# Gated cross-attention followed by a routed mixture-of-experts feed-forward layer

A Trainium2 kernel in raw Bass, and a series of changes to it. Each change is traced through the code, then its result is given.

The kernel first runs cross-attention over 16 tiles of 128 tokens: the tensor engine projects, transposes and multiplies into the PSUM tensors `pS`, `pT`, `pA` and `pB`, while the scalar and vector engines evacuate them and gpsimd handles biases and normalisation factors. The finished rows, with their statistics, are stored to `scratch` in four groups of four tiles. In the second phase up to 23 expert slots are worked off: gpsimd gathers each slot's rows into one of six `zin` buffers, the tensor, scalar and vector engines run the expert's two layers, and gpsimd scatters the result from one of two `yo` buffers to the output. Every engine has its own instruction stream. Counting semaphores order the streams: one per event name in `g`, and others for loads, row stores, gathers (`gsem`) and scatters (`osem`).

## The inputs

The reference program's inputs, by name, type and shape:

~~~text
x: float32 [2, 1024, 256]
ctx_1024: float32 [2, 77, 256]
mask_BxS2_bf0: bool [2, 77]
g_xattn: float32 [1]
g_ffn: float32 [1]
L0_xattn_wq: float32 [256, 256]
L0_xattn_bq: float32 [256]
L0_xattn_wk: float32 [256, 256]
L0_xattn_bk: float32 [256]
L0_xattn_wv: float32 [256, 256]
L0_xattn_bv: float32 [256]
L0_xattn_wo: float32 [256, 256]
L0_xattn_bo: float32 [256]
L0_ffn_Wr: float32 [256, 8]
L0_ffn_br: float32 [8]
L0_ffn_ln_g: float32 [256]
L0_ffn_ln_b: float32 [256]
L0_ffn_W1: float32 [8, 256, 1024]
L0_ffn_b1: float32 [8, 1024]
L0_ffn_W2: float32 [8, 1024, 256]
L0_ffn_b2: float32 [8, 256]
~~~

## The kernel

This version passes the check below. Parts that the changes do not touch are left out, as marked.

~~~python
from contextlib import ExitStack
import concourse.bass as bass
from concourse import mybir
F32 = mybir.dt.float32
F32R = mybir.dt.float32r
BF16 = mybir.dt.bfloat16
I32 = mybir.dt.int32
U8 = mybir.dt.uint8
ALU = mybir.AluOpType
ACT = mybir.ActivationFunctionType
AX = mybir.AxisListType
B, S, D = 2, 1024, 256
H, DH = 16, 16
LK = 77
E, F = 8, 1024
T = B * S
NT = T // 128
TPB = NT // B
NS = NT + E - 1
NC = 10
HK = H * LK
PW = 260
NEG = -1.0e30
EPS = 1e-5
WARM = (6, 2, 7, 14, 9, 11, 5)
ROUND = 1.5 * 2.0 ** 30
CONST_COLS = [
# ... lines 28 to 31 left out
CONST_AT = {}
# ... lines 33 to 36 left out
CONST_W = _at
def chunk_head(c):
    return min((128 * c) // LK, H - 3)
class Count:
    def __init__(self):
        self.n = 0
    def up(self):
        self.n += 1
        return self.n
def flamingo(nc, x, ctx_in, mask, g_x, g_f, wq, bq, wk, bk, wv, bv, wo, bo,
             Wr, br, ln_g, ln_b, W1, b1, W2, b2, consts, sel, out):
    scratch = nc.dram_tensor("rows_dram", [T, PW], F32, kind="Internal").ap()
    x_rows = x.rearrange("b s d -> (b s) d")
    out_rows = out.rearrange("b s d -> (b s) d")
    with ExitStack() as ctx:
        tiles_only = ExitStack()
        def sb(name, shape, dt=F32, to=ctx):
            return to.enter_context(nc.sbuf_tensor(name, shape, dt))
        def sbt(name, shape, dt=F32):
            return sb(name, shape, dt, tiles_only)
        def sem(name):
            return ctx.enter_context(nc.semaphore(name))
# ... lines 59 to 82 left out
        VB = sbt("VB", [128, B, NC, 51])
# ... lines 84 to 93 left out
        XX = sbt("XX", [128, 4, 128])
        QT = sbt("QT", [128, 2, 128])
        mx = sbt("mx", [128, 2, H])
        Pb = sbt("Pb", [128, 2, NC * 128])
        PT = sbt("PT", [128, 2, NC, 128])
        rden = sbt("rden", [128, 2, H])
        On = sbt("On", [128, D])
        OT = sbt("OT", [128, 2, 128])
# ... lines 102 to 110 left out
        R = PTf.bitcast(BF16)[:, 0:3 * NT * 24].rearrange("p (i v s) -> p i v s", v=3, s=24)
# ... lines 112 to 126 left out
        KT = stage("W2", 2 * LK).rearrange("p (m k) -> p m k", m=2)
        CV = stage("W2", 2 * B * LK).rearrange("p (k b n) -> p k b n", k=2, b=B)
        vnat = stage("W2", B * H * 17, LK).rearrange("p (b h w) -> p b h w", b=B, w=17)
        brow = stage("W2", 128, 8)
        KI = stage("W2", B * LK).rearrange("p (b k) -> p b k", b=B)
# ... lines 132 to 138 left out
        pS = ctx.enter_context(nc.psum_tensor("pS", [128, 4, 512], F32))
        pT = ctx.enter_context(nc.psum_tensor("pT", [128, 2, 512], F32))
        pA = ctx.enter_context(nc.psum_tensor("pA", [128, 512], F32))
        pB = ctx.enter_context(nc.psum_tensor("pB", [128, 512], F32))
        LOADS = ["id", "ctx", "wk", "mr", "bq", "bk", "bv", "x0", "wq", "cst", "x1", "wv", "sel", "x2", "bm", "gx",
                 "gf", "wo", "bo", "br", "wr", "lng", "lnb", "x4", "x8", "x12", "up", "bst"]
        d = {n: sem(f"d_{n}") for n in LOADS}
        d_W1 = [sem(f"d_W1_{e_}") for e_ in range(E)]
        d_W2 = [sem(f"d_W2_{e_}") for e_ in range(E)]
        d_rows = sem("d_rows")
        d_last_rows = sem("d_last_rows")
        EVENTS = [
            "pe_ctxT", "pe_valid", "pe_wT", "pe_bq", "pe_wr", "pe_vcol", "pe_xT", "pe_x2T", "pe_K", "pe_V", "pe_VB", "pe_Q", "pe_S",
            "pe_PT", "pe_PV", "pe_OT", "pe_pr", "pe_lg", "pe_rank", "pe_ids", "pe_b1", "pe_zT", "pe_h",
            "pe_y",
            "act_ctxT", "act_wT", "act_XX", "act_X2", "act_KT", "act_Q", "act_P", "act_PT", "act_OT", "act_tg",
            "act_ge", "act_b96", "act_R0", "act_zn", "act_W1", "act_W2h", "act_h", "act_hT",
            "dve_own", "dve_ones", "dve_ones32", "dve_wr", "dve_bst", "dve_vrow", "dve_valid", "dve_CV", "dve_ck", "dve_bcol", "dve_vcol", "dve_mv1",
            "dve_xh", "dve_Kbd", "dve_bias0", "dve_Sm", "dve_V", "dve_VB", "dve_pois", "dve_On", "dve_x2", "dve_mv2",
            "dve_lg", "dve_oh", "dve_L0", "dve_gate", "dve_b96", "dve_rank", "dve_ohr", "dve_ohs",
# ... lines 159 to 193 left out
        HALVES = ((0, NT // 2), (NT // 2, NT))
        ohs_half = [R[:, i0:i1, 2, :] for i0, i1 in HALVES]
        def d_x(i):
            return d["x0"] if i == 0 else d["x1"] if i == 1 else d["x2"] if i < 4 else d[f"x{i // 4 * 4}"]
# ... lines 198 to 200 left out
        def logit_bank(i):
            return pB[:, 288:320].rearrange("p (t e) -> p t e", e=E)
# ... lines 203 to 210 left out
        def chunk_rows(c):
            return min(128, HK - 128 * c)
        tiles_only.close()
        zin = [sb(f"zin{n}", [128, PW]) for n in range(6)]
        NZ = len(zin)
# ... lines 216 to 228 left out
        def _(e):
# ... lines 230 to 234 left out
            def load_W1(x_):
                e.dma_start(W1s[:, 2048 * x_:2048 * x_ + 2048].rearrange("p (k f) -> p k f", k=2),
                            W1[x_].rearrange("(k p) f -> p k f", p=128)).then_inc(d_W1[x_], 16)
            def load_W2(x_):
                e.dma_start(W2s[:, 2048 * x_:2048 * x_ + 2048].rearrange("p (k f) -> p k f", k=8),
                            W2[x_].rearrange("(k p) f -> p k f", p=128)).then_inc(d_W2[x_], 16)
# ... lines 241 to 250 left out
            load_x(2, 4)
            e.dma_start(selv, sel[0:LK, 0:NC * 128]).then_inc(d["sel"], 16)
            e.dma_start(bmask, sel[:, NC * 128:NC * 179]).then_inc(d["bm"], 16)
            e.dma_start(bob[:, :], bo.partition_broadcast(128)).then_inc(d["bo"], 16)
            e.dma_start(brb[:, :], br.partition_broadcast(128)).then_inc(d["br"], 16)
            e.dma_start(wrs[:, :, :], Wr.rearrange("(k p) e -> p k e", p=128)).then_inc(d["wr"], 16)
            for c in range(1, 4):
                load_x(4 * c, 4 * c + 4)
            e.dma_start(upper, sel[:, NC * 179:NC * 179 + 128]).then_inc(d["up"], 16)
            e.wait_ge(g["dve_bst"], 1)
            for r in (0, 64, 96):
# ... lines 262 to 267 left out
            e.wait_ge(g["act_b96"], 15)
            e.wait_ge(g["dve_VB"], 2)
            e.wait_ge(g["dve_bcol"], 1)
            e.wait_ge(g["dve_pois"], 4)
            e.wait_ge(g["dve_bias0"], 2)
            e.wait_ge(g["pool_up"], 1)
            e.wait_ge(g["pool_Kbd"], 2)
            e.wait_ge(g["act_wT"], 4)
            for x_ in range(5, 8):
                e.wait_ge(g["dve_x2"], 2 * x_ - 2)
                load_W1(x_)
                e.wait_ge(g["dve_x2"], 2 * x_ - 1)
                load_W2(x_)
            e.wait_ge(g["pool_r2"], NT)
            e.wait_ge(g["dve_gate"], NT // 4)
            e.dma_start(scratch[T - 512:T, :].rearrange("(t p) d -> p t d", p=128), xs[:, NT - 4:NT, :]).then_inc(
                d_last_rows, 16)
        @block.gpsimd
        def _(e):
            own = Count()
            def rstd1(i):
                j = i % 4
                e.wait_ge(g["dve_mv1"], i + 1)
                e.tensor_scalar(mv1[:, j, 2:3], mv1[:, j, 1:2], EPS, None, ALU.add).then_inc(g["pool_own"], 1)
                e.wait_ge(g["pool_own"], own.up())
                e.tensor_tensor(mv1[:, j, 3:4], mv1[:, j, 2:3], mhalf[:, :], ALU.pow).then_inc(g["pool_r1"], 1)
            def x_plus_bias(i):
                e.wait_ge(g["dve_xh"], i + 1)
                e.tensor_tensor(xs[:, i, 0:D], xs[:, i, 0:D], bob[:, :], ALU.add).then_inc(g["pool_xb"], 1)
            def root2(i):
                j = i % 4
                e.wait_ge(g["dve_mv2"], i + 1)
                e.tensor_scalar(mv2[:, j, 2:3], xs[:, i, 257:258], EPS, None, ALU.add).then_inc(g["pool_own"], 1)
                e.wait_ge(g["pool_own"], own.up())
                e.tensor_tensor(r2[:, i:i + 1], mv2[:, j, 2:3], mhalf[:, :], ALU.pow).then_inc(g["pool_rp"], 1)
            def factor2(i):
                j = i % 4
                e.wait_ge(g["dve_mv2"], i + 1)
                e.tensor_scalar(mv2[:, j, 5:6], xs[:, i, 257:258], 1.0 + EPS, EPS * EPS, ALU.mult, ALU.add).then_inc(
                    g["pool_own"], 1)
                e.wait_ge(g["pool_own"], own.up())
                e.tensor_tensor(xs[:, i, 259:260], mv2[:, j, 5:6], mhalf[:, :], ALU.pow).then_inc(g["pool_r2"], 1)
            def store_rows(j):
                e.wait_ge(g["pool_r2"], 4 * j + 4)
                e.wait_ge(g["dve_gate"], j + 1)
                e.dma_start(scratch[512 * j:512 * j + 512, :].rearrange("(t p) d -> p t d", p=128),
                            xs[:, 4 * j:4 * j + 4, :]).then_inc(d_rows, 16)
            def gather(s):
                if s >= NZ:
                    e.wait_ge(g["dve_y"], s - NZ + 1)
                e.indirect_dma_start(
                    zin[s % NZ][:, :], None, scratch, bass.IndirectOffsetOnAxis(ap=idxg[:, s:s + 1], axis=0)
                ).then_inc(gsem[s % NZ], 16)
            def scatter(s):
                e.wait_ge(g["dve_y"], s + 1)
                e.indirect_dma_start(
                    out_rows, bass.IndirectOffsetOnAxis(ap=idxs[:, s:s + 1], axis=0), yo[:, s % 2, :], None,
                    bounds_check=T - 1, oob_is_err=False).then_inc(osem[s % 2], 16)
            def W2_low(s, c, r_expert):
                e.wait_ge(g["act_W2h"], 4 * s + c + 1)
                e.tensor_tensor(W2p[1][c][:, :], W2s[:, bass.ds(r_expert * 2048 + 512 * c, 512)], W2p[0][c][:, :],
                                ALU.subtract).then_inc(g["pool_W2l"], 1)
# ... lines 330 to 334 left out
            e.dma_start(bvr, bv.unsqueeze(0)).then_inc(d["bv"], 16)
            e.memset(mhalf[:, :], -0.5).then_inc(g["pool_own"], 1)
            own.up()
            rstd1(0)
# ... lines 339 to 345 left out
            for n in range(NT):
# ... lines 347 to 349 left out
                if n == 0:
                    rstd1(2)
                    e.wait_ge(d["bo"], 16)
                    e.wait_ge(g["act_tg"], 1)
                    e.tensor_scalar(bob[:, :], bob[:, :], tg[:, 0:1], None, ALU.mult).then_inc(g["pool_bo"], 1)
                    rstd1(3)
                    e.wait_ge(g["pool_bo"], 1)
# ... lines 357 to 362 left out
                if n == 3:
                    for m in range(2):
                        e.wait_ge(g["act_KT"], m + 1)
                        e.tensor_tensor(Kbd[:, 1, m, :].rearrange("p (j k) -> p j k", j=2),
                                        KT[:, m, :].unsqueeze(1).broadcast_to([128, 2, LK]), pairs,
                                        ALU.mult).then_inc(g["pool_Kbd"], 1)
                if n and n + 3 < NT:
                    rstd1(n + 3)
                if n + 2 < NT:
                    x_plus_bias(n + 2)
                if n % 4 == 0 and n >= 8:
                    store_rows(n // 4 - 2)
            y, z = NT - 2, NT - 1
            store_rows(2)
            root2(y)
            root2(z)
            factor2(y)
            factor2(z)
            r_new = {}
            e.wait_ge(g["dve_idxg"], 1)
            e.wait_ge(d_rows, 16 * (NT // 4 - 1))
            e.wait_ge(d_last_rows, 16)
            for s in range(4):
                gather(s)
            e.wait_ge(g["dve_slot"], 1)
            r0 = e.value_load(slot_e[0:1, 0:1], min_val=0, max_val=E - 1)
            e.wait_ge(d_W2[E - 1], 16)
            for x_ in range(E - 1):
                e.wait_ge(d_W2[x_], 16)
            W2_low(0, 2, r0)
            W2_low(0, 3, r0)
            r_new[1] = (e.value_load(slot_e[0:1, 1:2], min_val=0, max_val=E - 1),
                        e.value_load(slot_new[0:1, 1:2], min_val=0, max_val=1))
            used = e.value_load(slot_e[0:1, NS:NS + 1], min_val=NT, max_val=NS)
            def slot(s):
                if s:
                    r_e, new = r_new[s]
                    with e.If(new > 0):
                        W2_low(s, 2, r_e)
                        W2_low(s, 3, r_e)
                    with e.Else():
                        e.memset(ticks[2][:, s:s + 1], 0.0).then_inc(g["pool_W2l"], 2)
                    scatter(s - 1)
                if s + 2 < NS:
                    r_new[s + 2] = (e.value_load(slot_e[0:1, s + 2:s + 3], min_val=0, max_val=E - 1),
                                    e.value_load(slot_new[0:1, s + 2:s + 3], min_val=0, max_val=1))
                if s + 4 < NS:
                    gather(s + 4)
            def from_slot(s):
                with e.If(used > s):
                    slot(s)
                    if s + 1 < NS:
                        from_slot(s + 1)
                    else:
                        scatter(s)
                with e.Else():
                    scatter(s - 1)
            e.wait_ge(g["dve_idxs"], 1)
            for s in range(NT):
                slot(s)
            from_slot(NT)
        @block.scalar
        def _(e):
            def copy_xT(i):
                e.wait_ge(g["pe_xT"], i + 1)
                if i:
                    e.wait_ge(g["pe_Q"], 2 * i)
                e.activation(XX[:, 0:2, :].rearrange("p k n -> p (k n)"), pA[:, 0:256], ACT.Copy).then_inc(
                    g["act_XX"], 1)
            def copy_x2T(i):
# ... lines 433 to 443 left out
            def query(i):
                for m in range(2):
                    e.wait_ge(g["pe_Q"], 2 * i + m + 1)
                    if i:
                        e.wait_ge(g["pe_S"], i)
                    e.activation(QT[:, m, :], (pA, bank["T0"])[m][:, 0:128], ACT.Identity,
                                 bias=bqc[:, m:m + 1]).then_inc(g["act_Q"], 1)
            def exp(i, m):
                p2 = Pb[:, i % 2, 616 * m:616 * m + 616]
                e.wait_ge(g["dve_Sm"], 2 * i + m + 1)
                e.activation(p2, p2, ACT.Exp, scale=0.25).then_inc(g["act_P"], 1)
            def copy_PT(i, grp):
                bk_ = bank[("T1", "T0", "T1")[grp]]
                e.wait_ge(g["pe_PT"], 3 * i + grp + 1)
                if i >= 2:
                    e.wait_ge(g["pe_PV"], i - 1)
                if grp < 2:
                    e.activation(PT[:, i % 2, 4 * grp:4 * grp + 4, :].rearrange("p c n -> p (c n)"), bk_,
                                 ACT.Copy).then_inc(g["act_PT"], 1)
                else:
                    e.activation(PT[:, i % 2, 8, :], bk_[:, 0:128], ACT.Copy)
                    e.activation(PT[0:80, i % 2, 9, :], bk_[0:80, 128:256], ACT.Copy).then_inc(g["act_PT"], 1)
            def copy_OT(i):
                e.wait_ge(g["pe_OT"], i + 1)
                if i:
                    e.wait_ge(g["pe_pr"], i)
                e.activation(OT[:, :, :].rearrange("p k n -> p (k n)"), pA[:, 256:512],
                             ACT.Copy).then_inc(g["act_OT"], 1)
            def gate_exp(j):
                e.wait_ge(g["dve_L0"], j + 1)
                e.activation(Lb[:, j % 2, 2, :, :], Lb[:, j % 2, 0, :, :], ACT.Exp).then_inc(g["act_ge"], 1)
            def bias_high(step, c):
                r = b96_rows[step]
                if step:
                    e.wait_ge(g["dve_b96"], nth_left[step - 1, c])
                e.activation(b96[r, D * c:D * c + D], bst[r, D * c:D * c + D], ACT.Copy).then_inc(g["act_b96"], 1)
# ... lines 480 to 537 left out
            r_of = {}
            def regs(s):
                r_of[s] = (e.value_load(slot_e[0:1, s:s + 1], min_val=0, max_val=E - 1),
                           e.value_load(slot_new[0:1, s:s + 1], min_val=0, max_val=1) if s else None)
            def W1_copy(s, k, n):
                e.activation(W1c[k][n][:, :], W1s[:, bass.ds(r_of[s][0] * 2048 + 1024 * k + 512 * n, 512)],
                             ACT.Copy).then_inc(g["act_W1"], 1)
            def W2_high(s, c):
                if s:
                    e.wait_ge(g["pe_y"], 2 * (s - 1) + c // 2 + 1)
                e.activation(W2p[0][c][:, :], W2s[:, bass.ds(r_of[s][0] * 2048 + 512 * c, 512)],
                             ACT.Copy).then_inc(g["act_W2h"], 1)
            def layer_in(s):
                e.wait_ge(g["pe_zT"], s + 1)
                if s >= 2:
                    e.wait_ge(g["pe_h"], 2 * (s - 2) + 2)
                for k in range(2):
                    e.activation(znf[s % 2][:, 128 * k:128 * k + 128], pA[:, 128 * k:128 * k + 128], ACT.Identity,
                                 scale=lgc[:, k:k + 1], bias=lbc[:, k:k + 1]).then_inc(g["act_zn"], 1)
            def relu(s):
                e.wait_ge(g["pe_h"], 2 * s + 1)
                if s >= 2:
                    e.wait_ge(g["dve_hT"], 2 * (s - 2) + 1)
                for c in range(4):
                    e.activation(hA[2 * (s % 2)][:, 128 * c:128 * c + 128],
                                 pS[:, 2 * (s % 2), 128 * c:128 * c + 128], ACT.Relu,
                                 bias=b1s[:, c, s:s + 1]).then_inc(g["act_h"], 1)
            def high(s, n):
                if n == 0:
                    e.wait_ge(g["act_h"], 4 * s + 4)
                else:
                    e.wait_ge(g["dve_h"], 4 * s + 4)
                if s >= 2:
                    e.wait_ge(g["pe_y"], 2 * (s - 2) + n + 1)
                e.activation(hT[s % 2][0][:, 512 * n:512 * n + 512], hA[2 * (s % 2) + n][:, :],
                             ACT.Copy).then_inc(g["act_hT"], 1)
            e.wait_ge(g["dve_slot"], 1)
            regs(0)
            e.wait_ge(g["pe_ids"], 1)
            for x_ in range(E):
                e.wait_ge(d_W1[x_], 16)
            W1_copy(0, 0, 0)
            W1_copy(0, 0, 1)
            for x_ in range(E):
                e.wait_ge(d_W2[x_], 16)
            W2_high(0, 0)
            W2_high(0, 1)
            regs(1)
            used = e.value_load(slot_e[0:1, NS:NS + 1], min_val=NT, max_val=NS)
            layer_in(0)
            layer_in(1)
            W2_high(0, 2)
            W2_high(0, 3)
            with e.If(r_of[1][1] > 0):
                e.wait_ge(g["pe_h"], 2)
                W1_copy(1, 0, 1)
            with e.Else():
                e.activation(ticks[0][0:1, 0:1], cst[0:1, 0:1], ACT.Copy).then_inc(g["act_W1"], 1)
            e.wait_ge(g["dve_b1"], 1)
            relu(0)
            high(0, 0)
            high(0, 1)
            def slot(s):
                if s:
                    with e.If(r_of[s][1] > 0):
                        for c in range(4):
                            W2_high(s, c)
                    with e.Else():
                        e.activation(ticks[0][0:1, 2 * s:2 * s + 1], cst[0:1, 0:1], ACT.Copy).then_inc(
                            g["act_W2h"], 4)
                if s + 1 < NS:
                    relu(s + 1)
                if s + 2 < NS:
                    layer_in(s + 2)
                if s + 1 < NS:
                    high(s + 1, 0)
                if s + 2 < NS:
                    regs(s + 2)
                    with e.If(r_of[s + 2][1] > 0):
                        e.wait_ge(g["pe_h"], 2 * (s + 1) + 2)
                        W1_copy(s + 2, 0, 1)
                    with e.Else():
                        e.activation(ticks[0][0:1, 2 * s + 1:2 * s + 2], cst[0:1, 0:1], ACT.Copy).then_inc(
                            g["act_W1"], 1)
                if s + 1 < NS:
                    high(s + 1, 1)
            def from_slot(s):
                with e.If(used > s):
                    slot(s)
                    if s + 1 < NS:
                        from_slot(s + 1)
                    else:
                        e.wait_ge(osem[s % 2], 16 * (s // 2 + 1))
                        e.wait_ge(osem[(s - 1) % 2], 16 * ((s - 1) // 2 + 1))
                        e.nop()
                with e.Else():
                    for o in range(s, min(s + 4, NS)):
                        e.wait_ge(gsem[o % NZ], 16 * (o // NZ + 1))
                    for o in (s - 2, s - 1):
                        e.wait_ge(osem[o % 2], 16 * (o // 2 + 1))
# ... lines 638 to 641 left out
        def _(e):
            own = Count()
            def stats1(i, other=iter(())):
                j = i % 4
                e.wait_ge(d_x(i), 16)
                e.bn_stats(st[:, j, 0:6], xs[:, i, 0:D]).then_inc(g["dve_own"], 1)
                t = own.up()
                next(other, None)
                e.wait_ge(g["dve_own"], t)
                e.bn_aggr(mv1[:, j, 0:2], st[:, j, 0:6]).then_inc(g["dve_mv1"], 1)
            def normed1(i):
# ... lines 653 to 655 left out
                e.tensor_scalar(xh[:, i % 2, :], xs[:, i, 0:D], mv1[:, i % 4, 0:1], mv1[:, i % 4, 3:4], ALU.subtract,
                                ALU.mult).then_inc(g["dve_xh"], 1)
            def mask_bias(b):
                e.tensor_scalar(scr[:, 80:157], valid[:, b, :], -1.0, 1.0, ALU.mult, ALU.add).then_inc(
                    g["dve_own"], 1)
                e.wait_ge(g["dve_own"], own.up())
                e.tensor_tensor(scr[:, 160:160 + LK], scr[:, 80:157], cv("causal"), ALU.max).then_inc(
                    g["dve_own"], 1)
                e.wait_ge(g["dve_own"], own.up())
                e.tensor_scalar(bias0[:, b, :], scr[:, 160:160 + LK], oma, None, ALU.mult).then_inc(
                    g["dve_bias0"], 1)
            def key_blocks(m):
# ... lines 668 to 672 left out
            def smax(i, m):
                e.wait_ge(g["pe_S"], i + 1)
                e.tensor_reduce(mx[:, i % 2, 8 * m:8 * m + 8].rearrange("p (n h) -> p n h", n=2), heads(m), AX.X,
                                ALU.max).then_inc(g["dve_own"], 1)
                return own.up()
# ... lines 678 to 697 left out
            def resid(i):
                e.wait_ge(g["pe_pr"], i + 1)
                e.wait_ge(g["pool_xb"], i + 1)
                e.tensor_tensor(xs[:, i, 0:D], pr_bank(i), xs[:, i, 0:D], ALU.add).then_inc(g["dve_x2"], 1)
# ... lines 702 to 717 left out
            def router(j):
                L, C = (Lb[:, j % 2, n, :, :] for n in (0, 1))
# ... lines 720 to 769 left out
            def value_blocks():
                for grp, bk_ in ((1, "T1"), (0, "B")):
                    e.wait_ge(g["pe_VB"], 2 - grp)
                    if grp:
                        e.wait_ge(d["bm"], 16)
                    e.tensor_tensor(
                        VB[:, :, 5 * grp:5 * grp + 5, :],
                        bank[bk_][:, 0:510].rearrange("p (c b w) -> p b c w", c=5, b=B),
                        bmask.rearrange("p (c w) -> p c w", c=NC)[:, 5 * grp:5 * grp + 5, :].unsqueeze(1).broadcast_to(
                            [128, B, 5, 51]), ALU.mult).then_inc(g["dve_VB"], 1)
# ... lines 780 to 852 left out
            e.tensor_tensor(CV.rearrange("p k b n -> p k (b n)"), pctx,
                            v2.unsqueeze(1).broadcast_to([128, 2, B * LK]), ALU.mult).then_inc(g["dve_CV"], 1)
            e.wait_ge(g["dve_own"], t_nb)
            e.tensor_scalar(nbc, nb, 1.0, None, ALU.max).then_inc(g["dve_own"], 1)
# ... lines 857 to 862 left out
            t_rn = own.up()
            e.tensor_scalar(KI, valid[:, :, :], -1.0, 1.0, ALU.mult, ALU.add).then_inc(g["dve_own"], 1)
            own.up()
            e.wait_ge(g["dve_own"], t_rn)
            e.tensor_tensor(cmean.rearrange("p (k b) -> p k b", k=2), csum.rearrange("p (k b) -> p k b", k=2),
                            rn.unsqueeze(1).broadcast_to([128, 2, B]), ALU.mult).then_inc(g["dve_own"], 1)
            t_mean = own.up()
            e.tensor_tensor(nall, nb[:, 0:1], nb[:, 1:2], ALU.add).then_inc(g["dve_own"], 1)
# ... lines 871 to 873 left out
            for k in range(2):
                for b in range(B):
                    e.scalar_tensor_tensor(out=CV[:, k, b, :], in0=KI[:, b, :],
                                           scalar=cmean[:, 2 * k + b:2 * k + b + 1], in1=CV[:, k, b, :],
                                           op0=ALU.mult, op1=ALU.add).then_inc(g["dve_ck"], 1)
            e.wait_ge(g["dve_own"], t_all)
            e.tensor_scalar(aall, nall, 0.0, None, ALU.is_equal).then_inc(g["dve_own"], 1)
# ... lines 881 to 885 left out
            e.tensor_scalar(vcol[0:LK, :], pB[0:LK, 32:96].rearrange("p (b n) -> p b n", b=B)[:, :, 0], aall[0:LK, :],
                            None, ALU.add).then_inc(g["dve_vcol"], 1)
            e.tensor_scalar(oma, aall, -NEG, NEG, ALU.mult, ALU.add).then_inc(g["dve_own"], 1)
            t_oma = own.up()
            e.wait_ge(d["cst"], 16)
# ... lines 891 to 898 left out
            def step(part):
                next(part, None)
            nothing = iter(())
            poisoned = poison()
            for n in range(NT):
                j = n // 4 - 1
                route = router(j) if n % 4 == 3 and j >= 0 else nothing
                gates = gate(j - 1) if n % 4 == 0 and j >= 1 else nothing
                t_max[0] = smax(n, 0)
                ssub(n, 0, t_max[0])
                step(gates)
                if n == 1:
                    value_blocks()
                t_max[1] = smax(n, 1)
                if n >= 2:
                    resid(n - 2)
                if n == 3:
                    e.wait_ge(d["br"], 16)
                step(gates)
                if 2 <= n <= 6:
                    step(poisoned)
                ssub(n, 1, t_max[1])
                step(route)
                if 2 <= n <= 6:
                    step(poisoned)
                if n >= 2:
                    stats2(n - 2, route)
                if n == 0:
# ... lines 927 to 929 left out
                    for b in range(B):
                        e.tensor_scalar(
                            vnat[:, b, :, 0:16], pB[0:LK, 256 * b:256 * b + 256].rearrange("p (h d) -> p h d", h=H),
                            vcol[0:LK, b:b + 1], None, ALU.mult).then_inc(g["dve_V"], 1)
                if n == 6:
                    for _ in poisoned:
# ... lines 936 to 950 left out
                if n == 2:
                    e.wait_ge(g["pe_PV"], n)
                    centre_router()
                if n % 4 == 2 and n >= 6:
                    e.wait_ge(g["pe_PV"], n)
                    logits(n // 4 - 1)
                if n:
# ... lines 958 to 1046 left out
            def regs(s):
                r_of[s] = (e.value_load(slot_e[0:1, s:s + 1], min_val=0, max_val=E - 1),
                           e.value_load(slot_new[0:1, s:s + 1], min_val=0, max_val=1) if s else None)
            def W1_copy(s, k, n):
                e.tensor_copy(W1c[k][n][:, :],
                              W1s[:, bass.ds(r_of[s][0] * 2048 + 1024 * k + 512 * n, 512)]).then_inc(g["dve_W1"], 1)
# ... lines 1053 to 1061 left out
            def W2_low(s, c):
                e.wait_ge(g["act_W2h"], 4 * s + c + 1)
                e.tensor_tensor(W2p[1][c][:, :], W2s[:, bass.ds(r_of[s][0] * 2048 + 512 * c, 512)], W2p[0][c][:, :],
                                ALU.subtract).then_inc(g["dve_W2l"], 1)
            def relu(s):
                e.wait_ge(g["pe_h"], 2 * s + 2)
                for c in range(4):
                    e.tensor_scalar(hA[2 * (s % 2) + 1][:, 128 * c:128 * c + 128],
                                    pS[:, 2 * (s % 2) + 1, 128 * c:128 * c + 128], b1s[:, 4 + c, s:s + 1], 0.0,
                                    ALU.add, ALU.max).then_inc(g["dve_h"], 1)
# ... lines 1072 to 1075 left out
            def layer_in(s):
                zi = zin[s % NZ]
                e.wait_ge(gsem[s % NZ], 16 * (s // NZ + 1))
                if s >= 2:
                    e.wait_ge(g["pe_zT"], s - 1)
                e.tensor_scalar(zn[s % 2][:, :], zi[:, 0:D], zi[:, 256:257], zi[:, 259:260], ALU.subtract,
                                ALU.mult).then_inc(g["dve_z"], 1)
# ... lines 1083 to 1112 left out
            def slot(s):
                if s:
                    with e.If(r_of[s][1] > 0):
                        W2_low(s, 0)
                        W2_low(s, 1)
                    with e.Else():
                        e.memset(ticks[1][0:1, 2 * s:2 * s + 1], 0.0).then_inc(g["dve_W2l"], 2)
                if s + 1 < NS:
                    relu(s + 1)
                if s + 2 < NS:
                    regs(s + 2)
                    W1_copies(s + 2)
                if s + 1 < NS:
                    low(s + 1, 0)
                    low(s + 1, 1)
                if s + 3 < NS:
                    layer_in(s + 3)
                out_rows_of(s)
            def from_slot(s):
                with e.If(used > s):
                    slot(s)
                    if s + 1 < NS:
                        from_slot(s + 1)
# ... lines 1136 to 1139 left out
        def _(e):
# ... lines 1141 to 1144 left out
            def transpose(o, i):
                n = i.shape[0]
                return e.transpose(o, i, ident[0:n, 0:n])
            def weight(n, bk_):
                e.wait_ge(d[n], 16)
                for k in range(2):
                    o = bank[bk_][:, 256 * k:256 * k + 256]
                    by_head = o.rearrange("p (m r x) -> p r m x", m=2, r=4)
                    for m in range(2):
                        t = transpose(by_head[:, 2 * m:2 * m + 2, :, :] if n in ("wq", "wk")
                                      else o[:, 128 * m:128 * m + 128], wr4[n][:, m, 128 * k:128 * k + 128])
                t.then_inc(g["pe_wT"], 1)
            def transpose_x(i):
                e.wait_ge(g["dve_xh"], i + 1)
                transpose(pA[:, 0:128], xh[:, i % 2, 0:128])
                transpose(pA[:, 128:256], xh[:, i % 2, 128:256]).then_inc(g["pe_xT"], 1)
            def transpose_x2(i):
                o = x2T_bank(i)
                e.wait_ge(g["dve_x2"], i + 1)
                if i == NT - 2:
                    e.wait_ge(g["act_PT"], 3 * NT)
                elif i == NT - 1:
                    e.wait_ge(g["act_X2"], i)
                elif i + 2 < NT:
                    e.wait_ge(g["act_PT"], 3 * (i + 1) + 2)
                transpose(o[:, 0:128], xs[:, i, 0:128])
                transpose(o[:, 128:256], xs[:, i, 128:256]).then_inc(g["pe_x2T"], 1)
            def query(i):
                e.wait_ge(g["act_XX"], i + 1)
                for m in range(2):
                    o = (pA, bank["T0"])[m][:, 0:128]
                    if m == 1 and i == 1:
                        e.wait_ge(g["act_wT"], 4)
                    if m == 1 and i >= 2:
                        e.wait_ge(g["act_PT"], 3 * (i - 2) + 2)
                    if m == 1 and i >= 3:
                        transpose_x2(i - 3)
                    for k in range(2):
                        t = e.matmul(o, wT["wq"][:, k, 128 * m:128 * m + 128], XX[:, k, :], start=(k == 0),
                                     stop=(k == 1))
                    t.then_inc(g["pe_Q"], 1)
            def scores(i):
                b, first = i // TPB, i % TPB == 0
                e.wait_ge(g["act_Q"], 2 * i + 2)
                if i:
                    e.wait_ge(g["dve_Sm"], 2 * i)
# ... lines 1191 to 1208 left out
            def transpose_P(i, grp):
                bk_ = ("T1", "T0", "T1")[grp]
                chunks = range(4 * grp, min(4 * grp + 4, NC))
                if grp == 0:
                    e.wait_ge(g["act_P"], 2 * i + 1)
                    if i:
                        e.wait_ge(g["act_PT"], 3 * i)
                    else:
                        e.wait_ge(g["act_wT"], 3)
                elif grp == 1:
                    e.wait_ge(g["act_P"], 2 * i + 2)
                    if i >= 2:
                        e.wait_ge(g["act_X2"], i - 1)
                else:
                    e.wait_ge(g["act_PT"], 3 * i + 1)
                    if i == 0:
                        e.wait_ge(g["dve_VB"], 1)
                for c in chunks:
                    n = chunk_rows(c)
                    t = transpose(bank[bk_][0:n, 128 * (c - 4 * grp):128 * (c - 4 * grp) + 128],
                                  Pb[:, i % 2, 128 * c:128 * c + n])
                t.then_inc(g["pe_PT"], 1)
            def attend(i, chunks):
                b = i // TPB
                for c in chunks:
                    n = chunk_rows(c)
                    h0 = chunk_head(c)
                    if c % 4 == 0:
                        e.wait_ge(g["act_PT"], 3 * i + c // 4 + 1)
                    if c == 0 and i == 0:
                        e.wait_ge(g["dve_VB"], 2)
                    elif c == 0:
                        e.wait_ge(g["dve_x2"], min(i, NT - 2))
                    t = e.matmul(pB[:, 17 * h0:17 * h0 + 51], PT[0:n, i % 2, c, :], VB[0:n, b, c, :], start=(c == 0),
                                 stop=(c == NC - 1), skip_group_check=True)
                if c == NC - 1:
                    t.then_inc(g["pe_PV"], 1)
            def transpose_O(i):
                e.wait_ge(g["dve_On"], i + 1)
                if i < NT - 2:
                    e.wait_ge(g["act_Q"], 2 * (i + 2) + 1)
                transpose(pA[:, 256:384], On[:, 0:128])
                transpose(pA[:, 384:512], On[:, 128:256]).then_inc(g["pe_OT"], 1)
            def project(i):
                e.wait_ge(g["act_OT"], i + 1)
                if i == 0:
                    e.wait_ge(g["act_wT"], 4)
                if i != NT - 2:
                    e.wait_ge(g["dve_On"], i + 1)
                for k in range(2):
                    t = e.matmul(pr_bank(i), OT[:, k, :], wT["wo"][:, k, :], start=(k == 0), stop=(k == 1))
                t.then_inc(g["pe_pr"], 1)
            def sum_router():
                e.wait_ge(d["wr"], 16)
                e.wait_ge(g["dve_ones32"], 1)
                e.wait_ge(g["dve_On"], 1)
                for k in range(2):
                    t = e.matmul(pB[:, 288:288 + E], ones32, wrs[:, k, :], start=(k == 0), stop=(k == 1))
                t.then_inc(g["pe_wr"], 1)
            def route(i):
                e.wait_ge(g["act_X2"], i + 1)
                if i == 0:
                    e.wait_ge(g["dve_wr"], 2)
                if i < NT - 2:
                    e.wait_ge(g["dve_On"], i + 2 if i < NT - 3 else NT)
                if i % 4 == 0 and i:
                    e.wait_ge(g["dve_lg"], i // 4)
                for k in range(2):
                    t = e.matmul(logit_bank(i)[:, i % 4, :], x2T_half(i)[:, k, :], wrs[:, k, :], start=(k == 0),
                                 stop=(k == 1), skip_group_check=True)
                t.then_inc(g["pe_lg"], 1)
            def ranks(grp):
                lo, hi = groups[grp]
                if grp == 0:
# ... lines 1283 to 1298 left out
            def value_rows():
                e.wait_ge(d["sel"], 16)
                e.wait_ge(g["dve_V"], 2)
                e.wait_ge(g["act_PT"], 1)
                for grp, bk_ in ((1, "T1"), (0, "B")):
                    for c in range(5 * grp, 5 * grp + 5):
# ... lines 1305 to 1340 left out
            e.wait_ge(g["dve_ck"], 4)
            for m in range(2):
                for k in range(2):
                    t = e.matmul(pS[:, 3 * m, 0:B * LK], wT["wk"][:, k, 128 * m:128 * m + 128],
                                 CV[:, k, :, :].rearrange("p b n -> p (b n)"), start=(k == 0), stop=(k == 1))
                t.then_inc(g["pe_K"], 1)
            weight("wv", "T1")
            for n in range(NT):
                scores(n)
                if n == 0:
                    e.wait_ge(g["act_Q"], 1)
                if n + 1 < NT:
                    transpose_x(n + 1)
                if n >= 2:
                    transpose_O(n - 2)
                if n == 2:
                    sum_router()
                if n >= 3:
                    route(n - 3)
                if n == 0:
                    weight("wo", "T0")
                    e.wait_ge(g["act_wT"], 3)
                    e.wait_ge(g["dve_vcol"], 1)
                    e.wait_ge(d["bv"], 16)
                    for b in range(B):
                        o = pB[0:LK, 256 * b:256 * b + 256]
                        for k in range(2):
                            e.matmul(o, ctxT[:, k, LK * b:LK * b + LK], wT["wv"][:, k, :], start=(k == 0), stop=False)
                        t = e.matmul(o, ones32[0:1, 0:LK], bvr, start=False, stop=True)
                    t.then_inc(g["pe_V"], 1)
                if n == 1:
                    value_rows()
                if n:
                    transpose_P(n - 1, 1)
                if n >= 2:
                    project(n - 2)
                if n:
                    transpose_P(n - 1, 2)
                if n + 1 < NT:
                    query(n + 1)
                else:
                    transpose_x2(n - 2)
                if n:
                    attend(n - 1, range(NC // 2))
                transpose_P(n, 0)
                if n:
                    attend(n - 1, range(NC // 2, NC))
            y, z = NT - 2, NT - 1
            transpose_P(z, 1)
            e.wait_ge(g["pool_up"], 1)
            ranks(0)
            transpose_O(y)
            transpose_P(z, 2)
            attend(z, range(NC))
            project(y)
            transpose_O(z)
            route(y - 1)
            transpose_x2(y)
            project(z)
            counts(0)
            transpose_x2(z)
            route(y)
            route(z)
# ... lines 1404 to 1416 left out
            def transpose_z(s):
                e.wait_ge(g["dve_z"], s + 1)
                e.wait_ge(g["act_zn"], 2 * s) if s else e.wait_ge(g["act_OT"], NT)
                transpose(pA[:, 0:128], zn[s % 2][:, 0:128])
                transpose(pA[:, 128:256], zn[s % 2][:, 128:256]).then_inc(g["pe_zT"], 1)
            def hidden(s, n):
                e.wait_ge(g["act_zn"], 2 * s + 2)
                e.wait_ge(g["act_W1"], 2 + s if n else 1 if s == 0 else 1 + s)
                e.wait_ge(g["dve_W1"], (n + 1) if s == 0 else 3 * s + 1 + n)
                if s >= 2:
                    if n:
# ... lines 1428 to 1436 left out
            def output(s):
# ... lines 1438 to 1441 left out
                for grp in range(2):
                    for parts in (((0, 0), (0, 1)), ((1, 0),)):
                        for c in range(4 * grp, 4 * grp + 4):
                            for a, b_ in parts:
                                if c == 4 * grp and (a, b_) == (0, 0):
                                    e.wait_ge(g["act_hT"], 2 * s + grp + 1)
                                    e.wait_ge(g["pool_W2l"] if grp else g["dve_W2l"], 2 * s + 1)
                                elif c == 4 * grp + 2 and (a, b_) == (0, 0):
                                    e.wait_ge(g["pool_W2l"] if grp else g["dve_W2l"], 2 * s + 2)
                                elif c == 4 * grp and a == 1:
                                    e.wait_ge(g["dve_hT"], 2 * s + grp + 1)
# ... lines 1453 to 1469 left out
            def slot(s):
                if s + 1 < NS:
                    hidden(s + 1, 0)
                if s + 2 < NS:
                    transpose_z(s + 2)
                if s + 1 < NS:
                    hidden(s + 1, 1)
                output(s)
            def from_slot(s):
                with e.If(used > s):
                    slot(s)
                    if s + 1 < NS:
                        from_slot(s + 1)
# ... lines 1483 to 1514 left out
_INS = ["x", "ctx_1024", "mask_BxS2_bf0", "g_xattn", "g_ffn", "L0_xattn_wq", "L0_xattn_bq", "L0_xattn_wk",
        "L0_xattn_bk", "L0_xattn_wv", "L0_xattn_bv", "L0_xattn_wo", "L0_xattn_bo", "L0_ffn_Wr", "L0_ffn_br",
        "L0_ffn_ln_g", "L0_ffn_ln_b", "L0_ffn_W1", "L0_ffn_b1", "L0_ffn_W2", "L0_ffn_b2"]
def kernel(**inputs):
# ... lines 1519 to 1526 left out
    for name, a in named:
        arrays[f"in_{name}_dram"] = a
        args.append(nc.dram_tensor(f"in_{name}_dram", a.shape, _mybir.dt.from_np(a.dtype), kind="ExternalInput").ap())
    args.append(nc.dram_tensor("out_0_dram", (B, S, D), F32, kind="ExternalOutput").ap())
# ... lines 1531 to 1534 left out
~~~

## The check

Each version is built for the chip and then run in the instruction-level simulator with its race detector on. The run must end, and the outputs must be finite and agree with the reference within bounds. A version can fail by a data race (a PSUM bank conflict among them), a semaphore race, a deadlock, NaN or inf, wrong values, a read of memory that it has not written, or a refusal by the build. The simulator fills memory that was never written with NaN and refuses most reads of bytes that still belong to an earlier tile.

## Change 1, to the kernel above

~~~diff
--- before.py
+++ after.py
@@ -146,7 +146,6 @@
         d_W1 = [sem(f"d_W1_{e_}") for e_ in range(E)]
         d_W2 = [sem(f"d_W2_{e_}") for e_ in range(E)]
         d_rows = sem("d_rows")
-        d_last_rows = sem("d_last_rows")
         EVENTS = [
             "pe_ctxT", "pe_valid", "pe_wT", "pe_bq", "pe_wr", "pe_vcol", "pe_xT", "pe_x2T", "pe_K", "pe_V", "pe_VB", "pe_Q", "pe_S",
             "pe_PT", "pe_PV", "pe_OT", "pe_pr", "pe_lg", "pe_rank", "pe_ids", "pe_b1", "pe_zT", "pe_h",
@@ -278,10 +277,6 @@
                 load_W1(x_)
                 e.wait_ge(g["dve_x2"], 2 * x_ - 1)
                 load_W2(x_)
-            e.wait_ge(g["pool_r2"], NT)
-            e.wait_ge(g["dve_gate"], NT // 4)
-            e.dma_start(scratch[T - 512:T, :].rearrange("(t p) d -> p t d", p=128), xs[:, NT - 4:NT, :]).then_inc(
-                d_last_rows, 16)
         @block.gpsimd
         def _(e):
             own = Count()
@@ -378,10 +373,10 @@
             root2(z)
             factor2(y)
             factor2(z)
+            store_rows(3)
             r_new = {}
             e.wait_ge(g["dve_idxg"], 1)
-            e.wait_ge(d_rows, 16 * (NT // 4 - 1))
-            e.wait_ge(d_last_rows, 16)
+            e.wait_ge(d_rows, 16 * NT // 4)
             for s in range(4):
                 gather(s)
             e.wait_ge(g["dve_slot"], 1)
@@ -402,21 +397,17 @@
                         W2_low(s, 3, r_e)
                     with e.Else():
                         e.memset(ticks[2][:, s:s + 1], 0.0).then_inc(g["pool_W2l"], 2)
-                    scatter(s - 1)
                 if s + 2 < NS:
                     r_new[s + 2] = (e.value_load(slot_e[0:1, s + 2:s + 3], min_val=0, max_val=E - 1),
                                     e.value_load(slot_new[0:1, s + 2:s + 3], min_val=0, max_val=1))
                 if s + 4 < NS:
                     gather(s + 4)
+                scatter(s)
             def from_slot(s):
                 with e.If(used > s):
                     slot(s)
                     if s + 1 < NS:
                         from_slot(s + 1)
-                    else:
-                        scatter(s)
-                with e.Else():
-                    scatter(s - 1)
             e.wait_ge(g["dve_idxs"], 1)
             for s in range(NT):
                 slot(s)
@@ -582,21 +573,21 @@
                 e.wait_ge(d_W2[x_], 16)
             W2_high(0, 0)
             W2_high(0, 1)
-            regs(1)
-            used = e.value_load(slot_e[0:1, NS:NS + 1], min_val=NT, max_val=NS)
             layer_in(0)
             layer_in(1)
             W2_high(0, 2)
             W2_high(0, 3)
+            e.wait_ge(g["dve_b1"], 1)
+            relu(0)
+            high(0, 0)
+            regs(1)
             with e.If(r_of[1][1] > 0):
                 e.wait_ge(g["pe_h"], 2)
                 W1_copy(1, 0, 1)
             with e.Else():
                 e.activation(ticks[0][0:1, 0:1], cst[0:1, 0:1], ACT.Copy).then_inc(g["act_W1"], 1)
-            e.wait_ge(g["dve_b1"], 1)
-            relu(0)
-            high(0, 0)
             high(0, 1)
+            used = e.value_load(slot_e[0:1, NS:NS + 1], min_val=NT, max_val=NS)
             def slot(s):
                 if s:
                     with e.If(r_of[s][1] > 0):
~~~

The change stores the last rows from the gpsimd queue under `d_rows`, issues `scatter(s)` at the end of `slot(s)`, and moves the scalar engine's first `relu` and `high` earlier. Two things are to be checked: whether `d_rows` at 64 means that all four stores to `scratch` have landed, and whether every used slot is scattered exactly once with a `dve_y` wait that can be met.

`store_rows(j)` adds 16 to `d_rows`, and its calls are now j = 0 at n = 8, j = 1 at n = 12, then j = 2 and 3 behind the loop. The wait `16 * NT // 4` is 64, or 4 * 16. By the Trainium skill's page "DMA: Bandwidth & Descriptors", each of 16 engines posts one increment after its data, so 64 needs all four stores complete. `store_rows(3)` waits for `pool_r2` at 16 and `dve_gate` at 4. The sync queue had these waits, and gpsimd stopped for that store before its first gather, so neither count needs later gpsimd work.

`slot(s)` holds the only `scatter(s)` and runs once for 0 to 15 and once for each further s below `used`. The tensor queue's `output(s)` waits for `pool_W2l` at 2s + 2, which gpsimd supplies ahead of that scatter. The vector queue's `layer_in(s + 3)` needs `gather(s + 3)`, also issued earlier. So `dve_y` reaches s + 1. The moved `relu(0)` needs `hidden(0, 0)`, whose `act_W1` wait of 1 is already met. The `act_W1` count of 3 that `W1_copy(1, 0, 1)` now gives later is first awaited by `hidden(1, 1)` in the tensor queue's `slot(0)`; `dve_b1`, awaited ahead of `relu(0)` as before, is raised in lines left out.

Verdict: it passes the check.

Result: the version passed the check.

## Change 2, on top of change 1

This one passes the check and is taken as given; a later change starts from it.

~~~diff
--- before.py
+++ after.py
@@ -146,6 +146,7 @@
         d_W1 = [sem(f"d_W1_{e_}") for e_ in range(E)]
         d_W2 = [sem(f"d_W2_{e_}") for e_ in range(E)]
         d_rows = sem("d_rows")
+        d_last_rows = sem("d_last_rows")
         EVENTS = [
             "pe_ctxT", "pe_valid", "pe_wT", "pe_bq", "pe_wr", "pe_vcol", "pe_xT", "pe_x2T", "pe_K", "pe_V", "pe_VB", "pe_Q", "pe_S",
             "pe_PT", "pe_PV", "pe_OT", "pe_pr", "pe_lg", "pe_rank", "pe_ids", "pe_b1", "pe_zT", "pe_h",
@@ -297,11 +298,16 @@
                 e.tensor_tensor(r2[:, i:i + 1], mv2[:, j, 2:3], mhalf[:, :], ALU.pow).then_inc(g["pool_rp"], 1)
             def factor2(i):
                 j = i % 4
-                e.wait_ge(g["dve_mv2"], i + 1)
-                e.tensor_scalar(mv2[:, j, 5:6], xs[:, i, 257:258], 1.0 + EPS, EPS * EPS, ALU.mult, ALU.add).then_inc(
-                    g["pool_own"], 1)
+                e.wait_ge(g["pool_rp"], i + 1)
+                e.tensor_tensor(mv2[:, j, 4:5], r2[:, i:i + 1], r2[:, i:i + 1], ALU.mult).then_inc(g["pool_own"], 1)
                 e.wait_ge(g["pool_own"], own.up())
-                e.tensor_tensor(xs[:, i, 259:260], mv2[:, j, 5:6], mhalf[:, :], ALU.pow).then_inc(g["pool_r2"], 1)
+                e.tensor_tensor(mv2[:, j, 5:6], mv2[:, j, 4:5], xs[:, i, 257:258], ALU.mult).then_inc(g["pool_own"], 1)
+                e.wait_ge(g["pool_own"], own.up())
+                e.tensor_scalar(mv2[:, j, 5:6], mv2[:, j, 5:6], EPS, None, ALU.add).then_inc(g["pool_own"], 1)
+                e.wait_ge(g["pool_own"], own.up())
+                e.tensor_tensor(mv2[:, j, 6:7], mv2[:, j, 5:6], mhalf[:, :], ALU.pow).then_inc(g["pool_own"], 1)
+                e.wait_ge(g["pool_own"], own.up())
+                e.tensor_tensor(xs[:, i, 259:260], r2[:, i:i + 1], mv2[:, j, 6:7], ALU.mult).then_inc(g["pool_r2"], 1)
             def store_rows(j):
                 e.wait_ge(g["pool_r2"], 4 * j + 4)
                 e.wait_ge(g["dve_gate"], j + 1)
~~~

## Change 3, on top of change 2

~~~diff
--- before.py
+++ after.py
@@ -146,7 +146,6 @@
         d_W1 = [sem(f"d_W1_{e_}") for e_ in range(E)]
         d_W2 = [sem(f"d_W2_{e_}") for e_ in range(E)]
         d_rows = sem("d_rows")
-        d_last_rows = sem("d_last_rows")
         EVENTS = [
             "pe_ctxT", "pe_valid", "pe_wT", "pe_bq", "pe_wr", "pe_vcol", "pe_xT", "pe_x2T", "pe_K", "pe_V", "pe_VB", "pe_Q", "pe_S",
             "pe_PT", "pe_PV", "pe_OT", "pe_pr", "pe_lg", "pe_rank", "pe_ids", "pe_b1", "pe_zT", "pe_h",
@@ -403,6 +402,7 @@
                         W2_low(s, 3, r_e)
                     with e.Else():
                         e.memset(ticks[2][:, s:s + 1], 0.0).then_inc(g["pool_W2l"], 2)
+                    scatter(s - 1)
                 if s + 2 < NS:
                     r_new[s + 2] = (e.value_load(slot_e[0:1, s + 2:s + 3], min_val=0, max_val=E - 1),
                                     e.value_load(slot_new[0:1, s + 2:s + 3], min_val=0, max_val=1))
~~~

The change removes the declaration of `d_last_rows` and issues `scatter(s - 1)` in `slot(s)` for nonzero `s`, with `scatter(s)` still at its end. Two things are to be checked: whether `osem[s % 2]` rises by exactly what its waits count for each slot, and whether `yo[:, s % 2, :]` keeps a slot's rows until every scatter that reads them has finished.

`slot(0)` skips the new line because of `if s:` and ends with `scatter(0)`. `slot(1)` then issues `scatter(s - 1)`, which is `scatter(0)` again, and ends with `scatter(1)`. Every used slot but the last is thus scattered twice and adds 32 to `osem[s % 2]`, where the scalar queue's closing waits `16 * (o // 2 + 1)` count 16.

Both `scatter(0)` calls use `idxs[:, 0:1]` and `yo[:, 0, :]`, so they write the same rows of `out_rows`. The second waits for `dve_y` at 1, met before the first was issued, and the gpsimd queue never waits on `osem`. The Trainium skill's page "DMA: Bandwidth & Descriptors" says that sharing a queue does not order two DMAs, so the writes race. Their bytes are equal, so this pair alone would not harm a chip.

A second fault is that 16 on `osem[0]` no longer shows both reads of `yo[:, 0, :]` finished. Slot 2's output needs `pool_W2l` at 6, given behind the second `scatter(0)`, so the race of the two writes is met first.

Verdict: it fails with a data race.

Result: the version failed with a data race.

~~~text
RaceCondition: Single-core race (core 0)
WRITE(out_0_dram) without proper synchronization with prior op WRITE(out_0_dram) that updates d_o0 to 16, but this WRITE only waited on d_o0 >= 0. Both are SDMA packets (numbered per (queue, engine) ring, over the whole run, in the order their producers registered them): prior is packet #14 on SWDGE queue 0 (qPoolDynamic) engine 0; current is packet #15 on SWDGE queue 0 (qPoolDynamic) engine 0: same ring (engine 0), but no packet from #14 up to (not including) #15 carries DMB or WB, and a bit on the later packet itself orders nothing before it. Remedy: DMB or WB on the earlier packet (or one b [cut]
[cut]
~~~

## Change 4, to the kernel above

~~~diff
--- before.py
+++ after.py
@@ -402,12 +402,12 @@
                         W2_low(s, 3, r_e)
                     with e.Else():
                         e.memset(ticks[2][:, s:s + 1], 0.0).then_inc(g["pool_W2l"], 2)
-                    scatter(s - 1)
                 if s + 2 < NS:
                     r_new[s + 2] = (e.value_load(slot_e[0:1, s + 2:s + 3], min_val=0, max_val=E - 1),
                                     e.value_load(slot_new[0:1, s + 2:s + 3], min_val=0, max_val=1))
                 if s + 4 < NS:
                     gather(s + 4)
+                scatter(s)
             def from_slot(s):
                 with e.If(used > s):
                     slot(s)
~~~

The change replaces `scatter(s - 1)` near the start of `slot(s)` by `scatter(s)` at its end, and leaves `from_slot` as it is. Two things are to be checked: whether every path through `slot` and `from_slot` scatters each used slot as often as the `osem` waits count, and whether `dve_y` can reach `s + 1` before the gpsimd queue goes on to slot `s + 1`.

`slot(s)` now ends with `scatter(s)`, so the loop over `range(NT)` scatters slots 0 to 15, and each `slot(s)` taken in `from_slot` scatters its own. `from_slot` still has `scatter(s - 1)` in its Else and `scatter(s)` where s + 1 equals `NS`. Every run reaches exactly one of them. With `used` at 16, `from_slot(16)` issues `scatter(15)`, which `slot(15)` had issued; with `used` at 23, `scatter(22)` is repeated. The last used slot's `osem` gets 16 too many.

`dve_y` can reach s + 1: `output(s)` waits for `pool_W2l` at 2s + 2, which gpsimd supplies ahead of `scatter(s)`. The repeated scatter waits for the same `dve_y` count as the first, already met.

The gpsimd queue has no wait on `osem`, and issue order is not completion order. Two DMAs therefore write the same rows of `out_rows` unordered, a data race. Their bytes are equal, so their order alone harms no chip. A second fault comes later: the scalar tail's `16 * (o // 2 + 1)` can be filled by both copies' increments before every row has landed.

Verdict: it fails with a data race.

Result: the version failed with a data race.

~~~text
RaceCondition: Single-core race (core 0)
WRITE(out_0_dram) without proper synchronization with prior op WRITE(out_0_dram) that updates d_o1 to 160, but this WRITE only waited on d_o1 >= 144. Both are SDMA packets (numbered per (queue, engine) ring, over the whole run, in the order their producers registered them): prior is packet #50 on SWDGE queue 0 (qPoolDynamic) engine 0; current is packet #51 on SWDGE queue 0 (qPoolDynamic) engine 0: same ring (engine 0), but no packet from #50 up to (not including) #51 carries DMB or WB, and a bit on the later packet itself orders nothing before it. Remedy: DMB or WB on the earlier packet (or on [cut]
[cut]
~~~
